# A change to a kernel

A Trainium2 kernel in Tile for eight cores. Each change is traced through the code before it is run; then its result is given, and at the end why.

## The inputs

From the reference program:

~~~python
kernel_name = 'mk_adaln_ffn_d1_seqx_r4_e15d12'
~~~

The reference program's inputs, by name, type and shape, before any split over the cores:

~~~text
x: bfloat16 [64, 64, 1024]
cond_128: bfloat16 [64, 128]
L0_cond_W0: bfloat16 [128, 128]
L0_cond_b0: bfloat16 [128]
L0_cond_W1: bfloat16 [128, 128]
L0_cond_b1: bfloat16 [128]
L0_cond_W2: bfloat16 [128, 8]
L0_cond_b2: bfloat16 [8]
L0_cond_weight: bfloat16 [8, 64, 64, 1]
L0_cond_bias_k: bfloat16 [8, 64]
L0_ffn_W: bfloat16 [1024, 1024]
L0_ffn_b: bfloat16 [1024]
L0_ffn_A: bfloat16 [64, 1024]
L0_ffn_B: bfloat16 [1024, 64]
L0_ffn_gate_w: bfloat16 [4, 1024]
L0_ffn_gate_b: bfloat16 [4]
~~~

## The kernel

This version passes the check below.

~~~python
from concourse import mybir, masks
import concourse.bass as bass
from concourse.libnrt import CoreAddress, logical_to_physical_core_id, get_dma_mask_from_physical
BF = mybir.dt.bfloat16
F32 = mybir.dt.float32
ACTF = mybir.ActivationFunctionType
ALU = mybir.AluOpType
AX = mybir.AxisListType
E = mybir.EngineType
CORES = ("core_a", "core_b", "hbm")
LOWEST = -3.0e38
SPAN = [(64, 65), (65, 67), (67, 71), (71, 72)]
def input_shard_spec():
    return {"x": (CORES, None, None), "cond_128": (CORES, None), "L0_ffn_W": ("hbm", None)}
def kernel(tc, ins, outs):
    nc = tc.nc
    out = outs[0][:, :, :].rearrange("(r g b) i f -> r g (b i) f", r=8, g=4)
    x = ins["x"][:, :, :].rearrange("(g b) i f -> g (b i) f", g=4)
    W = ins["L0_ffn_W"][:, :].rearrange("(r p) d -> p r d", p=128)
    row = lambda n: ins[n][:].rearrange("(o k) -> o k", o=1)
    col = lambda n: ins[n][:].rearrange("(p o) -> p o", o=1)
    steps = [(g, h0, 256) for g0 in (0, 2) for j in (0, 256) for g in (g0, g0 + 1) for h0 in (j, j + 512)]
    NST = len(steps)
    with (
        tc.sbuf_pool(name="const", bufs=1) as const,
        tc.sbuf_pool(name="small", bufs=2) as small,
        tc.psum_pool(name="psm", bufs=1) as psm,
        tc.psum_pool(name="ptp", bufs=3) as ptp,
        tc.psum_pool(name="py", bufs=2) as py,
        tc.psum_pool(name="po", bufs=2) as po,
        tc.manual_schedule(),
    ):
        T = lambda shape, name, dt=BF: const.tile(shape, dt, name=name)
        condT, w0, w1, w2 = T([128, 8], "condT"), T([128, 128], "w0"), T([128, 128], "w1"), T([128, 8], "w2")
        b0, b1, b2 = T([128, 1], "b0"), T([128, 1], "b1"), T([1, 8], "b2")
        wk, bk = T([128, 4, 64], "wk"), T([128, 4], "bk")
        xs = [T([128, 1024], f"xs{g}") for g in range(4)]
        wnr = [T([128, 1024], f"wn{r}") for r in range(4)]
        agn, gb4, gb = T([68, 1024], "agn"), T([1, 4], "gb4"), T([128, 72], "gb")
        bn, BT = T([128, 8, 64], "bn"), T([65, 1024], "BT")
        rcv = [T([128, 8, steps[s][2]], f"rcv{s}") for s in range(NST)]
        osb = [T([128, steps[s][2]], f"osb{s}") for s in range(NST)]
        ident, ones = T([128, 128], "ident"), T([128, 512], "ones")
        D, Gbd = T([128, 16], "D"), [T([128, 128], f"Gbd{g}") for g in range(4)]
        S, w2x, b2x = T([68, 8], "S"), T([128, 8, 16], "w2x"), T([1, 8, 16], "b2x")
        ones16, ones128 = T([128, 128], "ones16"), T([128, 128], "ones128")
        zT = [T([65, 128], f"zT{g}") for g in range(4)]
        cm = [T([128, 9], f"cm{g}", F32) for g in range(4)]
        floor, dummy = T([128, 8], "floor", F32), T([128, 1], "dummy", F32)
        agT = T([128, 8, 72], "agT")
        WT = [T([128, 2, 2, 8, 128], f"WT{j}") for j in range(2)]
        yT = [T([128, 8, 128], f"yT{g}") for g in range(4)]
        gbc = T([128, 4, 128], "gbc")
        halves = {nc.scalar: nc.scalar.partition_id() % 2}
        nc.sync.dma_start(out=condT[:], in_=ins["cond_128"][:, :].rearrange("b d -> d b"))
        nc.sync.dma_start(out=w0[:], in_=ins["L0_cond_W0"][:, :])
        nc.gpsimd.dma_start(out=b1[:], in_=col("L0_cond_b1"))
        nc.sync.dma_start(out=b0[:], in_=col("L0_cond_b0"))
        nc.sync.dma_start(out=w1[:], in_=ins["L0_cond_W1"][:, :])
        nc.sync.dma_start(out=w2[:], in_=ins["L0_cond_W2"][:, :])
        nc.sync.dma_start(out=b2[:], in_=row("L0_cond_b2"))
        nc.vector.memset(ones[:, 0:128], 1.0)
        nc.vector.memset(ones[:, 128:512], 1.0)
        nc.sync.dma_start(out=wk[:], in_=ins["L0_cond_weight"][:, :, :, :].rearrange("k (o c) i u -> (k o) c (i u)", c=4))
        masks.make_identity(nc, ident[:])
        nc.gpsimd.dma_start(out=agn[64:68, :], in_=ins["L0_ffn_gate_w"][:, :])
        nc.gpsimd.dma_start(out=wnr[0][:], in_=W[:, 0])
        nc.gpsimd.dma_start(out=wnr[1][:], in_=W[:, 1])
        cc_ctx = tc.collective(replica_groups=[list(range(8))], shared_outs=[r[:] for r in rcv] + [w[:] for w in WT], sems=NST + 4)
        cc = cc_ctx.__enter__()
        nc.sync.dma_start(out=gb4[:], in_=row("L0_ffn_gate_b"))
        nc.sync.dma_start(out=bk[:], in_=ins["L0_cond_bias_k"][:, :].rearrange("k (o c) -> (k o) c", c=4))
        nc.sync.dma_start(out=xs[0][:], in_=x[0])
        nc.sync.dma_start(out=agn[0:64, :], in_=ins["L0_ffn_A"][:, :])
        nc.sync.dma_start(out=BT[64:65, :], in_=row("L0_ffn_b"))
        nc.sync.dma_start(out=wnr[2][:], in_=W[:, 2])
        nc.sync.dma_start(out=bn[:], in_=ins["L0_ffn_B"][:, :].rearrange("(p q) j -> p q j", p=128))
        nc.scalar.activation(dummy[:], ones[:, 0:1], ACTF.Gelu)
        nc.vector.memset(ones16[:], 1.0 / 16)
        nc.vector.memset(ones128[:], 1.0 / 128)
        for g in range(4):
            nc.vector.memset(Gbd[g][:], 0.0)
        nc.vector.memset(gb[:], 0.0)
        nc.vector.memset(floor[:], LOWEST)
        for g in range(4):
            nc.vector.memset(zT[g][64:65, :], 1.0)
            nc.vector.memset(cm[g][:], LOWEST)
        halves[nc.vector] = nc.vector.partition_id() % 2
        with nc.allow_low_precision("0/1 entries"):
            nc.vector.tensor_reduce(D[:], ident[:].rearrange("p (m o) -> p o m", m=8), axis=AX.X, op=ALU.add)
        for k, (a, b) in enumerate(SPAN):
            nc.vector.tensor_copy(S[:, a - 64:b - 64], ident[0:68, 64 + k:65 + k].to_broadcast([68, b - a]))
        warm = po.tile([128, 512], F32, name="op")
        def keep_warm(n, times=1):
            for _ in range(times):
                nc.tensor.matmul(warm[:, 0:n], ones[:, 0:128], ones[:, 0:n], start=True, stop=True)
        V, A = nc.vector.tensor_copy, nc.scalar.copy
        def w_turn(rc):
            src = wnr[rc]
            tp = ptp.tile([128, 8, 128], BF, name="tp")
            for c in range(8):
                nc.tensor.transpose(tp[:, c, :], src[:, c * 128:(c + 1) * 128], ident[:])
            return tp
        def w_block(rc, eng):
            tp = w_turn(rc)
            w_out(rc, tp, eng)
        def w_out(rc, tp, eng):
            half = halves[nc.vector if eng == V else nc.scalar]
            eng(WT[rc // 2][:, rc % 2, bass.ds(half, 1)], tp[:].unsqueeze(1))
        def ag_block(eng):
            tp = ptp.tile([128, 8, 128], BF, name="tp")
            for c in range(8):
                nc.tensor.transpose(tp[:, c, 0:64], agn[0:64, c * 128:(c + 1) * 128], ident[0:64, 0:64])
            eng(agT[:, :, 0:64], tp[:, :, 0:64])
            gt = po.tile([128, 512], F32, name="op")
            for c in range(8):
                nc.tensor.matmul(gt[:, 8 * c:8 * c + 8], agn[:, c * 128:(c + 1) * 128], S[:], start=True, stop=True)
            nc.scalar.copy(agT[:, :, 64:72], gt[:, 0:64].rearrange("p (c n) -> p c n", c=8))
        def b_block(eng):
            tp = ptp.tile([128, 8, 128], BF, name="tp")
            for c in range(8):
                nc.tensor.transpose(tp[0:64, c, :], bn[:, c, :], ident[:])
            eng(BT[0:64, :].rearrange("j (p c) -> j c p", c=8), tp[0:64])
        keep_warm(128, 2)
        keep_warm(512, 4)
        keep_warm(128, 2)
        m1 = psm.tile([128, 512], F32, name="sm")
        nc.tensor.matmul(m1[:, 0:8], w0[:], condT[:], start=True, stop=True)
        keep_warm(128, 6)
        h1 = small.tile([128, 8], BF, name="h1")
        nc.scalar.activation(h1[:], m1[:, 0:8], ACTF.Gelu, bias=b0[:])
        m2 = py.tile([128, 512], F32, name="yp")
        nc.tensor.matmul(m2[:, 0:8], w1[:], h1[:], start=True, stop=True)
        h2 = small.tile([128, 8], BF, name="h2")
        nc.scalar.activation(h2[:], m2[:, 0:8], ACTF.Gelu, bias=b1[:])
        nc.scalar.activation(dummy[:], h2[:, 0:1], ACTF.Exp, scale=0.0)
        nc.vector.tensor_copy(w2x[:], w2[:].unsqueeze(2).to_broadcast([128, 8, 16]))
        nc.vector.tensor_copy(b2x[:], b2[:].unsqueeze(2).to_broadcast([1, 8, 16]))
        L = psm.tile([128, 512], F32, name="sm")
        Ls = py.tile([128, 512], F32, name="yp")
        keep_warm(128, 5)
        nc.tensor.matmul(L[:, 0:64].rearrange("p (b k) -> p b k", b=8), ones[0:1, 0:128], b2[:].unsqueeze(1).to_broadcast([1, 8, 8]), start=True, stop=False)
        for b in range(8):
            nc.tensor.matmul(L[:, 8 * b:8 * b + 8], h2[:, b:b + 1].to_broadcast([128, 128]), w2[:], start=False, stop=(b == 7))
        nc.tensor.matmul(Ls[:, 0:8], w2x[:].rearrange("p k n -> p (k n)"), h2[:], start=True, stop=False)
        nc.tensor.matmul(Ls[:, 0:8], b2x[:].rearrange("o k n -> o (k n)"), ones[0:1, 0:8], start=False, stop=True)
        mx = small.tile([128, 8], F32, name="mx")
        nc.vector.tensor_reduce(mx[:], L[:, 0:64].rearrange("p (b k) -> p b k", b=8), axis=AX.X, op=ALU.max)
        tt = small.tile([128, 8], F32, name="tt")
        nc.vector.tensor_sub(tt[:], Ls[:, 0:8], mx[:])
        ex = small.tile([128, 8], BF, name="ex")
        nc.scalar.activation(ex[:], tt[:], ACTF.Exp)
        for k, (a, b) in enumerate(SPAN):
            nc.gpsimd.tensor_copy(gb[0:1, a:b], gb4[:, k:k + 1].to_broadcast([1, b - a]))
        keep_warm(128, 4)
        w0p = w_turn(0)
        keep_warm(128, 2)
        R = small.tile([128, 8, 16], BF, name="R")
        nc.vector.tensor_mul(R[:], ex[:].unsqueeze(2).to_broadcast([128, 8, 16]), D[:].unsqueeze(1).to_broadcast([128, 8, 16]))
        w_out(0, w0p, A)
        sums = py.tile([128, 512], F32, name="yp")
        nc.tensor.matmul(sums[:, 0:8], ones16[:], ex[:], start=True, stop=True)
        rs = small.tile([128, 8], F32, name="rs")
        nc.vector.reciprocal(rs[:], sums[:, 0:8])
        gqt = psm.tile([128, 512], F32, name="sm")
        gq = gqt[:, 0:256].rearrange("p (c q o) -> p c q o", c=4, q=4)
        Rt = R[:].rearrange("p (q t) o -> p t q o", t=2)
        for t in range(2):
            for c in range(4):
                nc.tensor.matmul(gq[64 * t:64 * t + 64, c], wk[:, c, :], Rt[:, t], start=True, stop=True)
        gbt = po.tile([128, 512], F32, name="op")
        gbq = gbt[:].rearrange("p (c b o) -> p c b o", c=4, b=8)
        for c in range(4):
            nc.tensor.matmul(gbq[:, c], bk[:, c:c + 1].to_broadcast([128, 128]), R[:], start=True, stop=True)
        w1p = w_turn(1)
        Gv = lambda q, t: Gbd[q][64 * t:64 * t + 64, 64 * t:64 * t + 64].rearrange("p (o c) -> p c o", c=4)
        rst = rs[:].rearrange("p (q t) -> p t q", t=2)
        gbv = gbc[:].rearrange("p q (t o c) -> p c (q t) o", t=2, c=4)
        def scaled(q, t, eng):
            ps = slice(64 * t, 64 * t + 64)
            if eng is nc.vector:
                nc.vector.tensor_scalar(Gv(q, t), gq[ps, :, q, :], rs[ps, 2 * q + t:2 * q + t + 1], None, ALU.mult)
            else:
                nc.scalar.activation(Gv(q, t), gq[ps, :, q, :], ACTF.Copy, scale=rs[ps, 2 * q + t:2 * q + t + 1])
        scaled(0, 0, nc.vector)
        scaled(0, 1, nc.vector)
        nc.vector.tensor_mul(gbv[:, :, 0:2, :], gbq[:, :, 0:2, :], rs[:, 0:2].unsqueeze(1).unsqueeze(3).to_broadcast([128, 4, 2, 16]))
        def y_half(g, hf, act):
            gv = gbc[:, g, :].unsqueeze(1).to_broadcast([128, 4, 128])
            yp = py.tile([128, 512], F32, name="yp")
            yv = yp[:].rearrange("p (c t) -> p c t", c=4)
            if act:
                nc.tensor.matmul(yv, ones128[:], gv, start=True, stop=False)
            for c in range(4):
                nc.tensor.matmul(yp[:, c * 128:(c + 1) * 128], xs[g][:, (hf * 4 + c) * 128:(hf * 4 + c + 1) * 128], Gbd[g][:], start=not act, stop=not act or c == 3)
            if act:
                nc.scalar.copy(yT[g][:, hf * 4:hf * 4 + 4, :], yv)
            else:
                nc.vector.tensor_add(yT[g][:, hf * 4:hf * 4 + 4, :], yv, gv)
        def y_both(g):
            y_half(g, 0, False)
            y_half(g, 1, False)
        def z_scores(g):
            zp = py.tile([128, 512], F32, name="yp")
            nc.tensor.matmul(zp[:, 0:72], ones[:, 0:128], gb[:], start=True, stop=False)
            for c in range(8):
                nc.tensor.matmul(zp[:, 0:72], yT[g][:, c, :], agT[:, c, :], start=False, stop=(c == 7))
            nc.vector.tensor_tensor_scan(cm[g][:, 1:9], zp[:, 64:72], floor[:], LOWEST, ALU.max, ALU.max)
            zm = small.tile([128, 64], BF, name="zm")
            nc.vector.scalar_tensor_tensor(zm[:].rearrange("p (m j) -> p m j", m=8), cm[g][:, 0:8].unsqueeze(2).to_broadcast([128, 8, 8]), cm[g][:, 8:9],
                                           zp[:, 0:64].rearrange("p (m j) -> p m j", m=8), ALU.is_lt, ALU.mult)
            return zm
        def z_turn(g, zm):
            tp = py.tile([128, 512], F32, name="yp")
            nc.tensor.matmul(tp[0:64, 0:128], zm[:], ident[:], start=True, stop=True)
            nc.vector.tensor_copy(zT[g][0:64, :], tp[0:64, 0:128])
        def o_main(s, c0=0, c1=8, op=None):
            g, h0, n = steps[s]
            op = po.tile([128, 512], F32, name="op") if op is None else op
            for c in range(c0, c1):
                nc.tensor.matmul(op[:, 0:n].rearrange("p (i n) -> p i n", i=2), yT[g][:, c, :], WT[h0 % 512 // 256][:, :, h0 // 512, c, :], start=(c == 0), stop=False)
            return op
        def o_end(s, op, act):
            g, h0, n = steps[s]
            hs = slice(h0, h0 + n)
            if act:
                nc.tensor.matmul(op[:, 0:n], ident[:], xs[g][:, hs], start=False, stop=False)
            nc.tensor.matmul(op[:, 0:n], zT[g][:], BT[:, hs], start=False, stop=True)
            if act:
                nc.scalar.copy(osb[s][:], op[:, 0:n])
            else:
                nc.vector.tensor_add(osb[s][:], op[:, 0:n], xs[g][:, hs])
        for t in range(2):
            scaled(1, t, nc.scalar)
        w_out(1, w1p, V)
        y_half(0, 0, False)
        y_half(0, 1, True)
        ag_block(V)
        nc.vector.tensor_mul(gbv[:, :, 2:8, :], gbq[:, :, 2:8, :], rs[:, 2:8].unsqueeze(1).unsqueeze(3).to_broadcast([128, 4, 6, 16]))
        b_block(A)
        zm = z_scores(0)
        def to_root(arm, s):
            r = arm.logical % 8
            if r != 0:
                tgt = logical_to_physical_core_id(arm.logical - r, arm.node_id_4)
                ca = CoreAddress.from_physical(tgt)
                m = get_dma_mask_from_physical(arm.pa.phys, tgt)
                cc.remote_dma(rcv[s][:, r, :], osb[s][:], remote_sem=cc.sems[s], pid=ca.pnc, routing_id=ca.rid, dma_engine_mask=m)
        def pool_arms(*work):
            for arm in tc.SwitchCoreId([E.Pool], n=128):
                r = arm.logical % 8
                tgt = logical_to_physical_core_id(arm.logical - r + (r ^ 1), arm.node_id_4)
                ca = CoreAddress.from_physical(tgt)
                m = get_dma_mask_from_physical(arm.pa.phys, tgt)
                back = get_dma_mask_from_physical(tgt, arm.pa.phys)
                for kind, k in work:
                    if kind == "send":
                        to_root(arm, k)
                        continue
                    if kind in ("load", "root load"):
                        if (r == 0) == (kind == "root load"):
                            nc.gpsimd.dma_start(out=xs[k][:], in_=x[k])
                        continue
                    half = r % 2 if kind == "give" else 1 - r % 2
                    piece = WT[k // 2][:, k % 2, half]
                    if kind == "give":
                        cc.remote_dma(piece, piece, remote_sem=cc.sems[NST + k], pid=ca.pnc, routing_id=ca.rid, dma_engine_mask=m)
                    else:
                        cc.wait_inc(cc.sems[NST + k], bin(back).count("1"), acquire=[piece])
        def finish(s, g_turn, zm, act=False):
            op = o_main(s, 0, 4)
            z_turn(g_turn, zm)
            o_main(s, 4, 8, op)
            o_end(s, op, act)
        def whole(s, act=False):
            o_end(s, o_main(s), act)
        pool_arms(("give", 0), ("give", 1))
        nc.gpsimd.dma_start(out=xs[1][:], in_=x[1])
        nc.gpsimd.dma_start(out=wnr[3][:], in_=W[:, 3])
        pool_arms(("take", 0), ("take", 1))
        p0 = o_main(0, 0, 5)
        z_turn(0, zm)
        o_main(0, 5, 8, p0)
        o_end(0, p0, False)
        whole(1)
        y_half(1, 0, False)
        y_half(1, 1, True)
        w_block(2, A)
        w_block(3, A)
        for q in range(2, 4):
            for t in range(2):
                scaled(q, t, nc.scalar)
        pool_arms(("root load", 2), ("root load", 3), ("send", 0), ("give", 2), ("send", 1), ("load", 2), ("load", 3), ("give", 3))
        zm = z_scores(1)
        finish(2, 1, zm)
        whole(3)
        pool_arms(("take", 2), ("take", 3))
        whole(4)
        whole(5)
        y_both(2)
        whole(6)
        zm = z_scores(2)
        whole(7)
        finish(8, 2, zm)
        y_both(3)
        whole(9)
        zm = z_scores(3)
        finish(10, 3, zm)
        for i in range(11, NST):
            whole(i)
        for arm in tc.SwitchCoreId([E.Pool, E.SP], n=128):
            r = arm.logical % 8
            if r == 0:
                cc.wait_entry_barrier(synchronizes=[])
                inc = 0
                for q in range(1, 8):
                    pq = logical_to_physical_core_id(arm.logical + q, arm.node_id_4)
                    inc += bin(get_dma_mask_from_physical(pq, arm.pa.phys)).count("1")
                for s in range(NST):
                    cc.wait_inc(cc.sems[s], inc, acquire=[rcv[s][:]])
                for s in range(NST):
                    g, h0, n = steps[s]
                    hs = slice(h0, h0 + n)
                    nc.sync.dma_start(out=out[0, g, :, hs], in_=osb[s][:])
                    nc.sync.dma_start(out=out[1:8, g, :, hs].rearrange("r p f -> p r f"), in_=rcv[s][:, 1:8, :])
            else:
                for s in range(2, NST):
                    to_root(arm, s)
        cc_ctx.__exit__(None, None, None)
~~~

## The check

Each version is built for the chip and then run in the instruction-level simulator with its race detector on. The run must end, and the outputs must be finite and agree with the reference within bounds. A version can fail by a data race, a semaphore race, a deadlock, NaN or inf, wrong values, a read of memory that it has not written, or a refusal by the build. The simulator fills memory that was never written with NaN and refuses most reads of bytes that still belong to an earlier tile. Tile gives a tile its slot at its first write; tiles of one tag take their slots in the order in which the code first writes them, while other ready work may be reordered; a deadlock over slots is found when the kernel is built.

## Change 1, to the kernel above

~~~diff
--- before.py
+++ after.py
@@ -19,7 +19,7 @@
     W = ins["L0_ffn_W"][:, :].rearrange("(r p) d -> p r d", p=128)
     row = lambda n: ins[n][:].rearrange("(o k) -> o k", o=1)
     col = lambda n: ins[n][:].rearrange("(p o) -> p o", o=1)
-    steps = [(g, h0, 256) for g0 in (0, 2) for j in (0, 256) for g in (g0, g0 + 1) for h0 in (j, j + 512)]
+    steps = [(g, h0, 256) for gs, j in (((0, 1, 2), 0), ((0, 1, 2), 256), ((3,), 0), ((3,), 256)) for g in gs for h0 in (j, j + 512)]
     NST = len(steps)
     with (
         tc.sbuf_pool(name="const", bufs=1) as const,
@@ -278,34 +278,34 @@
         nc.gpsimd.dma_start(out=xs[1][:], in_=x[1])
         nc.gpsimd.dma_start(out=wnr[3][:], in_=W[:, 3])
         pool_arms(("take", 0), ("take", 1))
-        p0 = o_main(0, 0, 5)
-        z_turn(0, zm)
-        o_main(0, 5, 8, p0)
-        o_end(0, p0, False)
-        whole(1)
-        y_half(1, 0, False)
-        y_half(1, 1, True)
+        def split(s, at, *between):
+            p = o_main(s, 0, at)
+            for f, *args in between:
+                f(*args)
+            o_main(s, at, 8, p)
+            o_end(s, p, False)
+        split(0, 5, (z_turn, 0, zm))
+        split(1, 4, (y_half, 1, 0, False), (y_half, 1, 1, True))
         w_block(2, A)
+        zm = z_scores(1)
+        split(2, 6, (z_turn, 1, zm))
+        for t in range(2):
+            scaled(2, t, nc.scalar)
         w_block(3, A)
-        for q in range(2, 4):
-            for t in range(2):
-                scaled(q, t, nc.scalar)
-        pool_arms(("root load", 2), ("root load", 3), ("send", 0), ("give", 2), ("send", 1), ("load", 2), ("load", 3), ("give", 3))
-        zm = z_scores(1)
-        finish(2, 1, zm)
-        whole(3)
-        pool_arms(("take", 2), ("take", 3))
-        whole(4)
+        split(3, 4, (y_half, 2, 0, False), (y_half, 2, 1, True))
+        pool_arms(("root load", 2), ("root load", 3), ("send", 0), ("send", 1), ("load", 2), ("give", 2), ("load", 3), ("give", 3))
+        zm = z_scores(2)
+        split(4, 6, (z_turn, 2, zm))
+        for t in range(2):
+            scaled(3, t, nc.scalar)
         whole(5)
-        y_both(2)
+        pool_arms(("take", 2), ("take", 3), ("send", 2), ("send", 3))
         whole(6)
-        zm = z_scores(2)
         whole(7)
-        finish(8, 2, zm)
-        y_both(3)
-        whole(9)
+        whole(8)
+        split(9, 4, (y_half, 3, 0, False), (y_half, 3, 1, False))
         zm = z_scores(3)
-        finish(10, 3, zm)
+        split(10, 6, (z_turn, 3, zm))
         for i in range(11, NST):
             whole(i)
         for arm in tc.SwitchCoreId([E.Pool, E.SP], n=128):
@@ -324,6 +324,6 @@
                     nc.sync.dma_start(out=out[0, g, :, hs], in_=osb[s][:])
                     nc.sync.dma_start(out=out[1:8, g, :, hs].rearrange("r p f -> p r f"), in_=rcv[s][:, 1:8, :])
             else:
-                for s in range(2, NST):
+                for s in range(4, NST):
                     to_root(arm, s)
         cc_ctx.__exit__(None, None, None)
~~~

### Trace

**1. Inventory.**
- Hunk 1 rebuilds `steps`, which fixes the g, h0 and n behind every `rcv{s}`, `osb{s}`, `WT` index and output slice.
- Hunk 2 adds `split` and reorders the body. It touches the `op` and `yp` PSUM tags, the `tp` and `zm` tags, and `Gbd[2]`, `Gbd[3]`, `yT`, `zT`, `xs[2]`, `xs[3]`. It moves the `pool_arms` call that holds the loads, sends and gives to after step 3, and it adds sends 2 and 3 to the take call.
- Hunk 3 starts the final non-root send loop at 4 instead of 2.

**2. The new step table.** Unrolling gives:
- s0 (0,0), s1 (0,512), s2 (1,0), s3 (1,512), s4 (2,0), s5 (2,512)
- s6 (0,256), s7 (0,768), s8 (1,256), s9 (1,768), s10 (2,256), s11 (2,768)
- s12 (3,0), s13 (3,512), s14 (3,256), s15 (3,768)

That is 16 steps, each n=256, and every (g, quarter of 1024) appears once. `NST` stays 16, so `sems=NST + 4`, the `rcv` and `osb` tiles and their sizes are unchanged. The output slice uses the same table on every core, so coverage is complete.

**3. Which WT does each step need?** `WT[h0 % 512 // 256]` gives `WT[0]` for s0..s5 and s12, s13, and `WT[1]` for s6..s11 and s14, s15. Blocks 2 and 3 fill the local halves of `WT[1]`. `("take", 2), ("take", 3)` stands after `whole(5)` and before `whole(6)`, the first reader of `WT[1]`. The acquire therefore precedes the first read in trace order, and this place holds.

**4. Semaphores and sends.** Non-root cores send 0 and 1 in the moved call, 2 and 3 in the take call, and 4..15 at the tail, so each s is sent exactly once. The root waits `inc` per `cc.sems[s]`, summed over seven senders, and that count is unaffected. `osb[2]` and `osb[3]` are written in `split(2, ...)` and `split(3, ...)`, before their sends. The gives of 2 and 3 follow `w_block(2, A)` and `w_block(3, A)`. Could the takes wait on gives that come later? Every core traces its gives first, so no cycle between partners appears.

**5. `split` and the PSUM tags.** `split` opens one `op` tile, runs the between work, then finishes the same tile. For s1 the between work is `y_half(1, 0, False)` and `y_half(1, 1, True)`, which take two `yp` tiles and no `op` tile. For s2 it is `z_turn`, which takes one `yp` tile. With two slots in each tag, the older `yp` tiles are freed by DVE or ACT readers that are traced earlier. Those readers do not wait on the open `op` group. Interleaved matmuls go to other banks, so the `start=(c == 0)` of one group clears no bits of another. No slot cycle results.

**6. yT and zT by group.**
- s2 needs `yT[1]`, written in `split(1, ...)`, and `zT[1]`, written by `z_turn(1, zm)` at its sixth chunk, before `o_end`.
- s4 needs `yT[2]`, from `split(3, ...)`, and `zT[2]`, from `split(4, 6, (z_turn, 2, zm))`.
- s12 needs `yT[3]`, from `split(9, ...)`, and `zT[3]`, from `split(10, ...)`.

The `zm` argument is evaluated at the call, so each turn takes the right tile. The order among these is sound.

**7. Gbd.** `scaled(2, t, nc.scalar)` stands after `split(2, ...)` and before `split(3, ...)`, where `y_half(2, ...)` reads `Gbd[2]`. `scaled(3, ...)` stands before `split(9, ...)`. Both read `gq`, whose `sm` tag has no later tile, so the bank is still theirs. `gbc` columns 2 to 7 were multiplied in before `b_block`, which covers group 2 in `y_half(2, 1, True)`. These operands are ready.

**8. Who writes xs[2] before `y_half(2, 0, False)`?** The matmul there is `nc.tensor.matmul(yp[...], xs[g][:, ...], Gbd[g][:], ...)` with g=2 and chunks 0..3, then 4..7 for the second half. The writers of `xs` are:
- `nc.sync.dma_start(out=xs[0][:], in_=x[0])` in the preamble;
- `nc.gpsimd.dma_start(out=xs[1][:], in_=x[1])` after the first gives;
- `nc.gpsimd.dma_start(out=xs[k][:], in_=x[k])` inside `pool_arms`, for k=2 and k=3 only, under "load" or "root load".

Before the change, the call holding `("root load", 2)` stood ahead of `z_scores(1)` and well ahead of `y_both(2)`. After it, the text reads `split(3, 4, (y_half, 2, 0, False), (y_half, 2, 1, True))` and, on the next line, `pool_arms(("root load", 2), ("root load", 3), ...)`. The load of `xs[2]` is thus issued in trace order after all eight matmuls that read it, on root and non-root cores alike.

**9. Could the machine still order the load first?** Tile derives dependencies from the order in which accesses are traced. A read followed by a write makes the later DMA wait for the read, a write-after-read edge, and nothing makes the PE wait for the load. `tc.manual_schedule()` is also open, and no printed line adds a dependency from the load to the matmul. The reverse order would break that edge. The first read of `xs[2]` therefore always meets a const tile with no prior writer, whose slot Tile gives only at its first write.

**10. What follows if it runs on.** The bytes hold the NaN fill, which would pass through the matmul into `yT[2]`, into `z_scores(2)` and into every step with g=2 (s4, s5, s10, s11). `o_end` for s4 and s5 adds `xs[2]` after the load, but `yT[2]` is already spoilt.

**11. xs[3] and the rest.** `xs[3]` is loaded by the same call, before `split(9, ...)`, so group 3 is in order. `wnr[3]` is loaded before `w_block(3, A)`. The new operands are existing tiles, and the form `y_half(g, 1, True)` already runs for groups 0 and 1, so no engine or memory rule is newly at stake.

**12. Weighing.** The step table, semaphore counts, slots and takes close. The read of `xs[2]` ahead of its only load is certain on every core and every schedule. The forecast is a failure as a read of never-written memory, with NaN as its other possible face should the read only be met as a value.

Verdict before the run: it reads memory that it has not written, or goes out of bounds (chance of passing: 3 in 100).

### Result

The version read memory that it had not written, or went out of bounds.

~~~text
concourse.bass_interp.WorkerFailure: Worker process crashed during simulation: 1 (exit code 1), 2 (exit code 1), 3 (exit code 1), 4 (exit code 1), 5 (exit code 1), 6 (exit code 1), 7 (exit code 1), 8 (exit code 1)
Worker 1 raised RuntimeError: Attempt to read data for sbuf tensor xs2_125 (id: 17) accessed memory that's uninitialized
(The other workers' errors are in this exception's `raised`, and on stderr.)
~~~

## Trying a fix

Step 8 already found this fault. The tensor `xs2_125` (id 17) in Worker 1's error is `xs[2]`, read by the matmuls of `y_half(2, ...)` inside `split(3, ...)`, one line ahead of the `pool_arms` call with its only loads. The exit line lists workers 1 to 8.

~~~diff
--- before.py
+++ after.py
@@ -293,6 +293,6 @@
             scaled(2, t, nc.scalar)
         w_block(3, A)
+        pool_arms(("root load", 2), ("root load", 3), ("send", 0), ("send", 1), ("load", 2), ("give", 2), ("load", 3), ("give", 3))
         split(3, 4, (y_half, 2, 0, False), (y_half, 2, 1, True))
-        pool_arms(("root load", 2), ("root load", 3), ("send", 0), ("send", 1), ("load", 2), ("give", 2), ("load", 3), ("give", 3))
         zm = z_scores(2)
         split(4, 6, (z_turn, 2, zm))
~~~

With the two lines swapped, the reads of `xs[2]` follow its load on every core. The call still stands after `split(1, ...)` and both `w_block` calls, so `osb[0]`, `osb[1]` and the two given pieces are written. `xs[3]` is loaded there too, before `split(9, ...)`. No count or tile changes. The remaining risk is a second fault among the early sends 2 and 3 or the interleaved PSUM groups, which looks small. Chance of passing: 90 in 100.

The patched version passed the check.

The pass confirms that loading `xs[2]` ahead of `split(3, ...)` closes the fault, and the check met no second one; the patched version was not run on a chip. The swap cures it: the step table, every `split` and the early sends stay. Given up is only the call's place after step 3. Moving the call to just after `scaled(2, ...)` would not do unless `("give", 3)` stayed behind `w_block(3, A)`.

## Why change 1 failed

The deciding rule is that Tile takes dependencies from the order in which accesses are traced: a read traced before the only write makes the DMA wait for the matmuls, and nothing makes the matmuls wait for the DMA. In the first passing kernel the loads stood ahead of `y_both(2)`.

A chip would be harmed too (not run): group 2 would be computed from whatever bytes lay in that SBUF tile.

The trace in hindsight. Step 8 decided it, by listing the writers of `xs`, and step 9 rightly ruled out the reverse order. The recounts agree: 16 steps, each n=256; group 2 at s4, s5, s10, s11; sends 0 and 1, then 2 and 3, then 4..15. The result settles the doubt left in steps 10 and 12: the simulator refuses the read itself, so the NaN never has to travel into `yT[2]`. Step 11's order for `xs[3]` holds. The trace named no second fault, and the patched version showed none.

To carry over. When a reordering moves a compute call across a helper that hides loads among sends and gives, list every writer of each tile that the moved call reads, and check that writes covering all the bytes it reads are traced before it on each core's arm.
